# A change to a kernel

A Trainium2 kernel in raw Bass. Each change is traced through the code before it is run; then its result is given, and at the end why.

## The inputs

From the reference program:

~~~python
kernel_name = 'mk_decoder_preln_d2_seqx_r4_d52c7d'
~~~

The reference program's inputs, by name, type and shape:

~~~text
x: float32 [2, 1024, 256]
ctx_1024: float32 [2, 64, 256]
L0_attn_Wq: float32 [256, 1024]
L0_attn_Wkv: float32 [256, 2048]
L0_attn_Wo: float32 [1024, 256]
L0_attn_bo: float32 [256]
L0_attn_rel_emb: float32 [32, 16]
L0_xattn_Wq: float32 [256, 512]
L0_xattn_Wk: float32 [256, 512]
L0_xattn_Wv: float32 [256, 512]
L0_xattn_Wo: float32 [512, 256]
L0_xattn_bo: float32 [256]
L0_ffn_norm_weight: float32 [256]
L0_ffn_gate_weight: bfloat16 [8, 256]
L0_ffn_gate_bias: bfloat16 [8]
L0_ffn_mlp1_weight: bfloat16 [8, 512, 256]
L0_ffn_mlp1_bias: bfloat16 [8, 512]
L0_ffn_mlp2_weight: bfloat16 [8, 256, 256]
L0_ffn_mlp2_bias: bfloat16 [8, 256]
L1_attn_la_wqs: float32 [16, 256, 64]
L1_attn_la_wks: float32 [16, 256, 64]
L1_attn_la_wvs: float32 [16, 256, 64]
L1_attn_la_pw: float32 [1024, 256]
L1_attn_la_pb: float32 [256]
L1_attn_la_g: float32 [256]
L1_attn_la_b: float32 [256]
L1_attn_lf_w1: float32 [256, 1024]
L1_attn_lf_b1: float32 [1024]
L1_attn_lf_w2: float32 [1024, 256]
L1_attn_lf_b2: float32 [256]
L1_attn_lf_g: float32 [256]
L1_attn_lf_b: float32 [256]
L1_attn_sa_wqs: float32 [16, 256, 64]
L1_attn_sa_wks: float32 [16, 256, 64]
L1_attn_sa_wvs: float32 [16, 256, 64]
L1_attn_sa_pw: float32 [1024, 256]
L1_attn_sa_pb: float32 [256]
L1_attn_sa_g: float32 [256]
L1_attn_sa_b: float32 [256]
L1_attn_pf_w1: float32 [256, 1024]
L1_attn_pf_b1: float32 [1024]
L1_attn_pf_w2: float32 [1024, 256]
L1_attn_pf_b2: float32 [256]
L1_attn_pf_g: float32 [256]
L1_attn_pf_b: float32 [256]
L1_xattn_W_qa: float32 [8, 256, 256]
L1_xattn_b_qa: float32 [8, 256]
L1_xattn_W_ka: float32 [8, 256, 256]
L1_xattn_b_ka: float32 [8, 256]
L1_xattn_W_va: float32 [8, 256, 256]
L1_xattn_b_va: float32 [8, 256]
L1_xattn_W_qt: float32 [8, 256, 256]
L1_xattn_b_qt: float32 [8, 256]
L1_xattn_W_kt: float32 [8, 256, 256]
L1_xattn_b_kt: float32 [8, 256]
L1_xattn_W_vt: float32 [8, 256, 256]
L1_xattn_b_vt: float32 [8, 256]
L1_xattn_W_o: float32 [8, 256, 256]
L1_xattn_b_o: float32 [8, 256]
L1_xattn_W_ffn: float32 [8, 256, 256]
L1_xattn_b_ffn: float32 [8, 256]
L1_xattn_gamma: float32 [8, 256]
L1_xattn_beta: float32 [8, 256]
L1_xattn_gating_factor: float32 [8]
L1_ffn_Wg: float32 [256, 8]
L1_ffn_A: float32 [8, 256, 16]
L1_ffn_B: float32 [8, 16, 256]
~~~

## The kernel

This version passes the check below. Parts that the changes do not touch are left out, as marked.

~~~python
import math
from contextlib import ExitStack, contextmanager
import numpy as np
import concourse.bass as bass
from concourse import mybir
F32 = mybir.dt.float32
F32R = mybir.dt.float32r
BF16 = mybir.dt.bfloat16
ALU = mybir.AluOpType
ACT = mybir.ActivationFunctionType
AX = mybir.AxisListType
P = 128
D = 256
KC = D // P
# ... lines 15 to 18 left out
NCH = N // CH
PT = 2
CP = PT * P
NP = N // CP
# ... lines 23 to 25 left out
HP = H0 // 2
# ... lines 27 to 29 left out
E0, I0 = 8, 256
LIMIT, ALPHA = 7.0, 1.702
SEG = 32
FF = 1024
EH, EHD = 8, 32
# ... lines 35 to 51 left out
        self.sig, self.banks, self.units = sig, banks, units
        self.at = {u: i for i, u in enumerate(units)}
# ... lines 54 to 75 left out
def over_tiles(ap, n):
    return ap.unsqueeze(1).broadcast_to([ap.shape[0], n, ap.shape[1]])
def norm_buffers(sb, name, tiles=PT):
    return sb(f"{name}_st", [P, tiles, 6]), sb(f"{name}_mv", [P, tiles, 2]), sb(f"{name}_rs", [P, tiles])
def norm_stats(v, sig, ln, s, x, buffers):
    st, mv, _ = buffers
# ... lines 82 to 99 left out
def norm_apply(v, sig, ln, s, x, out, buffers):
    _, mv, rs = buffers
    v.wait_ge(sig(f"{ln}_rstd"), s + 1)
    for t in range(rs.shape[1]):
        v.tensor_scalar(out[:, t, :], x[:, t, :], mv[:, t, 0:1], rs[:, t:t + 1],
                        ALU.subtract, ALU.mult).then_inc(sig(f"{ln}_h"), 1)
def halves(bank):
    return bank.rearrange("p (m n) -> p m n", m=2)
def tiles_of(bank):
    return bank.rearrange("p (t d) -> p t d", t=PT)
def part_columns(pe, sig, banks, stage, n, rows, ident, dt=F32):
    bank = banks.take(pe, stage, n)
    if dt != F32:
        bank = bank.bitcast(dt)
# ... lines 114 to 119 left out
        bank = banks.take(pe, stage, s * (count // 2) + u)
# ... lines 121 to 126 left out
def part_rows(pe, sig, banks, stage, n, cols, weight, pieces, width=D):
    bank = banks.take(pe, stage, n)
# ... lines 129 to 138 left out
        bank = banks.take(pe, stage, s * (count // 2) + u)
# ... lines 140 to 147 left out
    bank = banks.take(pe, stage, n)
# ... lines 149 to 165 left out
def top_two_weights(v, sig, name, chain, rev, w, combine, s):
    m, eq, mark, one, two, rest, c = w["m"], w["eq"], w["mark"], w["one"], w["two"], w["rest"], w["c"]
    revb = over_tiles(rev[:, :], PT)
    chain(v.tensor_tensor(eq[:, :, :], rest[:, :, :], spread(m[:, 1, :], E0), ALU.is_equal))
    chain(v.tensor_tensor(eq[:, :, :], eq[:, :, :], revb, ALU.mult))
    chain(v.tensor_reduce(mark[:, :], eq[:, :, :], AX.X, ALU.max))
    chain(v.tensor_tensor(two[:, :, :], revb, spread(mark[:, :], E0), ALU.is_equal))
    v.wait_ge(sig(f"{name}_exp"), s + 1)
    chain(v.tensor_scalar(c[:, 1, :], w["e"][:, :], 1.0, None, ALU.add))
    chain(v.reciprocal(c[:, 1, :], c[:, 1, :]))
    chain(v.tensor_tensor(c[:, 2, :], c[:, 1, :], w["e"][:, :], ALU.mult))
    chain(v.tensor_tensor(one[:, :, :], one[:, :, :], spread(c[:, 1, :], E0), ALU.mult))
    chain(v.tensor_tensor(two[:, :, :], two[:, :, :], spread(c[:, 2, :], E0), ALU.mult))
    v.tensor_tensor(combine[:, :, :], one[:, :, :], two[:, :, :], ALU.add).then_inc(sig(f"{name}_combine"), 1)
def top_two_act(a, sig, name, w, s):
    a.wait_ge(sig(f"{name}_gap"), s + 1)
    a.activation(w["e"][:, :], w["c"][:, 3, :], ACT.Exp).then_inc(sig(f"{name}_exp"), 1)
# ... lines 183 to 185 left out
            "two": sb(f"{name}_two", [P, PT, E0]), "rest": sb(f"{name}_rest", [P, PT, E0]),
            "c": sb(f"{name}_c", [P, 4, PT])}
def prepare(nc, A, S, K, psum, hT, raw, W):
    ident, identb, mhalf = K["ident"], K["identb"], K["mhalf"]
    with ExitStack() as ctx:
        sig = Signals(nc, ctx, "s")
        def sb(name, shape, dt=F32):
            return ctx.enter_context(nc.sbuf_tensor(f"s_{name}", shape, dt))
# ... lines 194 to 203 left out
        gate = sb("gate", [P, 1])
# ... lines 205 to 207 left out
        units = [(c, k) for c in range(NCH) for k in range(KC)]
        empty = [(1, "table_out", 4), (2, "table_out", 4), (3, "table_out", 4), (4, "kb_out", 2),
                 (5, "bv_out", 1), (6, "ek_out", 4), (7, "ek_out", 8), (0, "ev_out", 1)]
        with nc.Block() as block:
# ... lines 212 to 322 left out
            def _(v):
# ... lines 324 to 337 left out
                for s in range(2):
# ... lines 339 to 346 left out
                    for hd in range(4):
                        rows = slice(hd * EHD, (hd + 1) * EHD)
# ... lines 349 to 362 left out
def self_attention(nc, A, S, K, psum):
    ident = K["ident"]
    with ExitStack() as ctx:
        def sb(name, shape, dt=F32):
            return ctx.enter_context(nc.sbuf_tensor(f"a_{name}", shape, dt))
# ... lines 368 to 373 left out
        GS = 2 * GQ // P
# ... lines 375 to 379 left out
        RING, SUMS = 4, 3 * GS
        sm = sb("sm", [P, RING, T])
        mn, rsum = sb("mn", [P, SUMS]), sb("rsum", [P, SUMS])
# ... lines 383 to 391 left out
        NU = len(proj)
# ... lines 393 to 417 left out
        def project_act(a, sig, n, b, bank):
# ... lines 419 to 422 left out
            for hl in range(2):
                rows = slice(hl * DH, (hl + 1) * DH)
# ... lines 425 to 429 left out
        def project_dve(v, sig, n, b, bank):
# ... lines 431 to 437 left out
            else:
                v.wait_ge(sig("proj_hi"), n // NU * 4 + n % NU + 1)
                for hl in range(2):
                    rows = slice(hl * DH, (hl + 1) * DH)
# ... lines 442 to 449 left out
        def project_pool(g, sig, n, b, parts=(KH, KL)):
# ... lines 451 to 488 left out
        sig = Signals(nc, ctx, "a")
# ... lines 490 to 500 left out
        with nc.Fori(0, HP // 2) as turn_no, turn(nc, sig) as block:
            @block.sync
            def _(sp):
# ... lines 504 to 517 left out
                for r in range(2):
                    sp.wait_ge(sig(f"st{r}"), 16 * NG // 2)
            @block.tensor
            def _(pe):
# ... lines 522 to 542 left out
                def values(g, part):
# ... lines 544 to 552 left out
                    for kt in range(part * per, (part + 1) * per):
                        for hl in range(2):
                            rows = slice(hl * DH, (hl + 1) * DH)
                            last = pe.matmul(bank_o[rows, 0:GQ], V[:, b, kt, rows], pT[:, g % 2, hl, kt, :],
                                             start=kt == 0, stop=kt == KT - 1)
                    if part == GS - 1:
                        pe.wait_ge(sig("inverse"), g + 1)
                        for i in range(GS):
                            t, hl = i // 2, i % 2
                            at = GS * g % SUMS + i
# ... lines 563 to 584 left out
            def _(a):
                def exps(n):
                    a.wait_ge(sig("biased"), n + 1)
                    at = n % SUMS
                    if n >= SUMS:
                        a.wait_ge(sig("o_ps"), n // GS - 2)
                    a.activation(sm[:, n % RING, :], sm[:, n % RING, :], ACT.Exp, scale=-1.0,
                                 bias=mn[:, at:at + 1], accum_out=rsum[:, at:at + 1]).then_inc(sig("exps"), 1)
                def spread_inverse(g):
# ... lines 594 to 596 left out
                    a.activation(inv[:, :], bank_o[:, GQ:2 * GQ], ACT.Copy).then_inc(sig("inv_out"), 1)
                exps(0)
                for n in range(NS):
# ... lines 600 to 604 left out
                    a.activation(probs(n, 0), psum[:, 4, :].rearrange("p (k q) -> p k q", k=4), ACT.Copy).then_inc(sig("pT_act"), 1)
# ... lines 606 to 617 left out
            def _(v):
                def biased(n):
# ... lines 620 to 625 left out
                    at = n % SUMS
                    v.tensor_tensor_reduce(out=sm[:, n % RING, :], in0=scores_bank(n), in1=strip[:, j, hl, qt * P:qt * P + T],
                                           scale=1.0, scalar=HUGE, op0=ALU.add, op1=ALU.min,
                                           accum_out=mn[:, at:at + 1]).then_inc(sig("biased"), 1)
                def normed(g):
                    v.wait_ge(sig("inv_out"), g + 1)
                    if g >= 2:
                        v.wait_ge(sig(f"st{g % 2}"), 16 * (g // 2))
                    v.tensor_tensor(o[:, g % 2, :], bank_o[:, 0:GQ], inv[:, :], ALU.mult).then_inc(sig("o_out"), 1)
# ... lines 635 to 666 left out
def start(nc, have, rows, weights, zeros=None):
    with nc.Block() as block:
        @block.sync
        def _(sp):
            for s, part in enumerate(rows):
                for dst, src in part:
                    sp.dma_start(dst, src).then_inc(have(f"rows{s}"), 16)
        @block.scalar
        def _(a):
            for name, dst, src in weights:
                a.dma_start(dst, src).then_inc(have(name), 16)
# ... lines 678 to 681 left out
def cross_and_mixture(nc, A, S, K, psum):
    ident, identb, mhalf, rev = K["ident"], K["identb"], K["mhalf"], K["rev"]
    with ExitStack() as ctx:
        sig, have = Signals(nc, ctx, "b"), Signals(nc, ctx, "bw")
        def sb(name, shape, dt=F32):
            return ctx.enter_context(nc.sbuf_tensor(f"b_{name}", shape, dt))
        wo, bwq, bwo = sb("wo", [P, HP, D]), sb("wq", [P, KC, 512]), sb("bwo", [P, 4, D])
        w1 = sb("w1", [P, KC, E0 * 2 * I0], BF16)
        w2b, w2 = sb("w2b", [P, E0, KC, D], BF16), sb("w2", [P, E0, KC, D], F32R)
        gw, gb = sb("gw", [P, KC, E0], BF16), sb("gb", [P, E0], BF16)
        b1b, b1 = sb("b1b", [P, E0, 2, KC], BF16), sb("b1", [P, E0, 2, KC])
        b2b, b2 = sb("b2b", [E0, D], BF16), sb("b2", [E0, D])
# ... lines 694 to 700 stand in the diff
        qT, bo = sb("qT", [P, 4, CP]), sb("bo", [P, 4, CP])
# ... lines 702 to 713 stand in the diff
        act_hi, act_lo = sb("act_hi", [P, 2, KC, CP], F32R), sb("act_lo", [P, 2, KC, CP], F32R)
# ... lines 715 to 738 stand in the diff
            return [(oT[:, r, :, :], S["oT"][:, :, tok].rearrange("h p n -> p h n")),
                    (x[:, r, :, :], A["x"][tok, :].rearrange("(t p) d -> p t d", p=P)),
                    (kb[:, r, :], S["kb"][s, :, :]),
                    (vb[:, r, :], S["vb"][s, :, :])]
        def loaded(eng, s):
            if s < 2:
                eng.wait_ge(have(f"rows{s}"), 16 * 4)
            else:
                eng.wait_ge(sig(f"ld{s % 2}"), 16 * 4 * (s // 2))
        start(nc, have, [inputs(0), inputs(1)],
              [("wo", wo[:, :, :], A["a_wo"]), ("bias", bo_a[:, :], A["a_bo"]), ("bias", bo_b[:, :], A["b_bo"]),
               ("wq", bwq[:, :, :], A["b_wq"]), ("bwo", bwo[:, :, :], A["b_wo"]),
               ("w2b", w2b[:, :, :, :], A["m_w2"]), ("w2b", b1b[:, :, :, :], A["m_b1"]), ("w2b", b2b[:, :], A["m_b2"]),
               ("gate", nw[:, :], A["m_nw"]), ("gate", gw[:, :, :], A["m_gw"]), ("gate", gb[:, :], A["m_gb"]), ("w1", w1[:, :, :], A["m_w1"])])
        with turn(nc, sig) as block:
            @block.sync
            def _(sp):
                def fetch(s):
                    sp.wait_ge(sig("ay_out"), s - 1)
                    sp.wait_ge(sig("bv_ps"), 2 * (s - 1))
                    for dst, src in inputs(s):
                        sp.dma_start(dst, src).then_inc(sig(f"ld{s % 2}"), 16)
                def store(s):
                    r = s % 2
                    sp.wait_ge(sig("x3"), s + 1)
                    sp.dma_start(S["x3"][s * CP:(s + 1) * CP, :].rearrange("(t p) d -> p t d", p=P),
                                 x3[:, r, :, :]).then_inc(sig(f"st{r}"), 16)
                    grid = S["x3p"].rearrange("(b i s t l) d -> b s l i t d", b=B, i=SEG, s=BP, t=PT)
# ... lines 767 to 776 stand in the diff
            def _(pe):
                def attention(stage, s):
                    r = s % 2
                    if stage == "ay":
                        loaded(pe, s)
                        pe.wait_ge(have("wo"), 16)
                        part_rows(pe, sig, banks, "ay", s, oT[:, r, :, :], wo, HP)
                    elif stage == "bT":
                        pe.wait_ge(sig("bn_h"), PT * (s + 1))
                        part_columns(pe, sig, banks, "bT", s, h, ident)
                    elif stage == "bq":
                        pe.wait_ge(sig("bT_out"), s + 1)
                        pe.wait_ge(have("wq"), 16)
                        part_projected(pe, sig, banks, "bq", s, bwq, hT, 4)
                    elif stage == "bs":
                        pe.wait_ge(sig("bq_out"), 2 * (s + 1))
                        bank = banks.take(pe, "bs", s)
# ... lines 794 to 799 left out
                    elif stage == "bp":
                        pe.wait_ge(sig("b_probs"), s + 1)
                        bank = banks.take(pe, "bp", s)
                        for t in range(PT):
                            last = pe.transpose(bank[:, t * P:(t + 1) * P],
                                                pr[:, t * XH:(t + 1) * XH, :].rearrange("p g k -> p (g k)"), ident[:, :])
                        last.then_inc(sig("bp_ps"), 1)
                    elif stage == "bv":
                        pe.wait_ge(sig("bp_out"), s + 1)
                        for u in range(2):
                            bank = banks.take(pe, "bv", 2 * s + u)
# ... lines 811 to 814 left out
                    elif stage == "by":
                        pe.wait_ge(sig("bv_out"), 2 * (s + 1))
                        pe.wait_ge(have("bwo"), 16)
                        part_rows(pe, sig, banks, "by", s, bo, bwo, 4)
                def gating(stage, s):
                    if stage == "mT":
                        pe.wait_ge(sig("m_normed"), PT * (s + 1))
                        part_columns(pe, sig, banks, "mT", s, nr, identb, dt=BF16)
                    elif stage == "mg":
                        pe.wait_ge(sig("mT_out"), s + 1)
                        pe.wait_ge(have("gate"), 16 * 3)
# ... lines 826 to 846 stand in the diff
                    for part in range(2):
                        bank = banks.take(pe, "m1", 2 * (s * E0 + e) + part)
# ... lines 849 to 855 stand in the diff
                    n = s * E0 + e
                    pe.wait_ge(sig("m_lo"), n + 1)
                    bank = banks.take(pe, "m2", n)
                    parts = [(half, k) for half in (act_hi, act_lo) for k in range(KC)]
                    for t in range(PT):
                        for i, (half, k) in enumerate(parts):
# ... lines 862 to 877 stand in the diff
                    n = s * E0 + e
                    a.wait_ge(sig("m_gate"), n + 1)
                    if n >= ER:
                        a.wait_ge(sig("m_gs"), n - ER + 1)
                    a.activation(sg[:, n % ER, :, :], gate[:, n % ER, :, :], ACT.Sigmoid, scale=ALPHA).then_inc(sig("m_sig"), 1)
                def high(s, e):
                    n = s * E0 + e
                    a.wait_ge(sig("m_act"), n + 1)
# ... lines 886 to 938 stand in the diff
                    n = s * E0 + e
# ... lines 940 to 983 stand in the diff
                def clipped(s, e):
                    n = s * E0 + e
                    v.wait_ge(sig("m1_ps"), 2 * n + 1)
                    if n >= ER:
                        v.wait_ge(sig("m_gs"), n - ER + 1)
                        v.wait_ge(sig("m_act"), n - ER + 1)
                    for m in range(KC):
                        last = v.tensor_scalar(gate[:, n % ER, m, :], banks("m1", 2 * n)[:, m * CP:(m + 1) * CP],
                                               b1[:, e, 0, m:m + 1], LIMIT, ALU.add, ALU.min)
                    last.then_inc(sig("m_gate"), 1)
                    v.wait_ge(sig("m1_ps"), 2 * n + 2)
                    for m in range(KC):
                        last = v.tensor_scalar(lin[:, n % ER, m, :], banks("m1", 2 * n + 1)[:, m * CP:(m + 1) * CP],
                                               b1[:, e, 1, m:m + 1], LIMIT + 1.0, ALU.add, ALU.min)
                    last.then_inc(sig("m1_out"), 2)
                def activated(s, e):
                    n = s * E0 + e
                    v.wait_ge(sig("m_gs"), n + 1)
                    v.wait_ge(sig("m1_out"), 2 * (n + 1))
                    if n >= 2:
                        v.wait_ge(sig("m_lo"), n - 1)
                    v.scalar_tensor_tensor(act[:, e % 2, :, :], lin[:, n % ER, :, :], 1.0 - LIMIT, gs[:, n % ER, :, :],
                                           ALU.max, ALU.mult).then_inc(sig("m_act"), 1)
                def weighted(s, e):
                    n = s * E0 + e
                    v.wait_ge(sig("m2_ps"), n + 1)
# ... lines 1010 to 1063 stand in the diff
                        chain(v.tensor_reduce(mx[:, :], sc, AX.X, ALU.max))
                        if s:
# ... lines 1066 to 1096 stand in the diff
                        v.tensor_scalar(b1[:, :, 1, :], b1b[:, :, 1, :], 1.0, None, ALU.add)
                        v.tensor_copy(w2[:, :, :, :], w2b[:, :, :, :]).then_inc(sig("wide"), 1)
# ... lines 1099 to 1112 stand in the diff
    src = S["x3"] if normed_first else S["a2p"]
    with ExitStack() as ctx:
        sig, have = Signals(nc, ctx, ph), Signals(nc, ctx, f"{ph}w")
        def sb(name, shape, dt=F32):
            return ctx.enter_context(nc.sbuf_tensor(f"{ph}_{name}", shape, dt))
        wqkv = sb("wqkv", [P, 3, 2, KC, H0 * DH], F32R)
        pw, w1, w2 = sb("pw", [P, 2, HP, D], F32R), sb("w1", [P, 2, KC, FF], F32R), sb("w2", [P, FF // P, D])
# ... lines 1120 to 1122 left out
        STORES = 16 * (P // SEG if normed_first else 1)
# ... lines 1124 to 1128 left out
        pr = sb("pr", [P, 2, H0, SEG])
# ... lines 1130 to 1133 left out
        split = [("wq", wqkv[:, 0, :, :, :], qT), ("wk", wqkv[:, 1, :, :, :], kT), ("wv", wqkv[:, 2, :, :, :], val),
                 ("pw", pw, h1), ("w1", w1, h1)]
# ... lines 1136 to 1138 left out
        units = []
# ... lines 1140 to 1159 left out
        banks = Banks(sig, [psum[:, i, :] for i in range(8)], units)
# ... lines 1161 to 1163 left out
        def loaded(eng, s):
            if s < 2:
                eng.wait_ge(have(f"rows{s}"), 16)
            else:
                eng.wait_ge(sig(f"ld_x{s % 2}"), 16 * (s // 2))
# ... lines 1169 to 1172 left out
        with turn(nc, sig) as block:
            @block.sync
            def _(sp):
                def fetch(s):
# ... lines 1177 to 1181 left out
                    dst, rows = rows_in(s)
                    sp.dma_start(dst, rows).then_inc(sig(f"ld_x{s % 2}"), 16)
# ... lines 1184 to 1189 left out
                def store(s):
                    sp.wait_ge(sig("result"), s + 1)
                    if normed_first:
                        grid = S["a2p"].rearrange("(b i s t l) d -> b s l i t d", b=B, i=SEG, s=BP, t=PT)
                        for l in range(P // SEG):
                            sp.dma_start(grid[s // BP, s % BP, l, :, :, :],
                                         w[l * SEG:(l + 1) * SEG, :, :]).then_inc(sig("st"), 16)
                    else:
                        sp.dma_start(S["x4p"][s * CP:(s + 1) * CP, :].rearrange("(t p) d -> p t d", p=P),
                                     w[:, :, :]).then_inc(sig("st"), 16)
                sp.wait_ge(sig("w_lo"), 4)
                sp.dma_start(whole(w1, h1), A[f"{ph}_w1"]).then_inc(have("w1"), 16)
# ... lines 1202 to 1210 left out
                sp.wait_ge(sig("st"), STORES * NP)
            @block.tensor
            def _(pe):
# ... lines 1214 to 1241 left out
                for s in range(NP + 1):
# ... lines 1243 to 1279 left out
                    if back:
                        pe.wait_ge(sig("f1_out"), 4 * s)
                        pe.wait_ge(have("w2"), 16)
# ... lines 1283 to 1401 left out
            def _(v):
# ... lines 1403 to 1449 left out
                def outputs(s, which):
                    for i in which:
                        v.wait_ge(sig("do_hi"), 4 * s + i + 1)
                        at = (slice(4 * (i % 2), 4 * (i % 2) + 4), slice(i // 2 * P, (i // 2 + 1) * P))
# ... lines 1454 to 1510 left out
def context_and_low_rank(nc, A, S, K, psum, out):
    ident, mhalf, rev = K["ident"], K["mhalf"], K["rev"]
    with ExitStack() as ctx:
        sig, have = Signals(nc, ctx, "e"), Signals(nc, ctx, "ew")
        def sb(name, shape, dt=F32):
            return ctx.enter_context(nc.sbuf_tensor(f"e_{name}", shape, dt))
        wq = sb("wq", [P, 4, KC, D])
        bq = sb("bq", [P, 4, KC])
# ... lines 1519 to 1531 left out
        NU = PT * KC
# ... lines 1533 to 1536 left out
        lg, comb = sb("lg", [P, PT, E0]), sb("comb", [P, PT, E0])
        two = top_two_buffers(sb, "top")
        hw, hwT = sb("hw", [P, PT, E0 * R]), sb("hwT", [P, 1, CP])
        def order(s):
            every = [("es", s, n) for n in range(NU)] + [
                ("eT", s + 1, 0), ("ey", s - 1, 0), ("fT", s - 2, 0), ("eq", s + 1, 0), ("eq", s + 1, 1),
                ("eq", s + 1, 2), ("ep", s, 0), ("fl", s - 2, 0), ("ep", s, 1), ("eq", s + 1, 3), ("gT", s - 1, 0), ("ep", s, 2), ("ep", s, 3),
                ("ew", s - 1, 0), ("eo", s, 0), ("fh", s - 2, 0), ("eo", s, 1), ("fo", s - 2, 0)]
            return [(stage, p, n) for stage, p, n in every if 0 <= p < NP]
        every_step = range(-1, NP + 2)
        per = {"eq": 4, "es": NU, "ep": NU, "eo": KC}
        units = [(stage, p * per.get(stage, 1) + n) for s in every_step for stage, p, n in order(s)]
        banks = Banks(sig, [psum[:, i, :] for i in range(8)], units)
# ... lines 1550 to 1554 left out
        with turn(nc, sig) as block:
# ... lines 1556 to 1566 left out
            def _(pe):
                def attention(stage, s, i):
# ... lines 1569 to 1691 left out
            def _(g):
                chain = Chain(g, sig("g_chain"))
                def first_sum(s):
                    g.wait_ge(sig("en_h"), PT * (s + 1))
                    g.wait_ge(have("vec"), 16)
                    if s >= HR:
                        g.wait_ge(sig("ey_out"), s - HR + 1)
                    g.tensor_tensor(hb[:, s % HR, :, :], h[:, :, :], over_tiles(vec[:, 0, :], PT), ALU.add).then_inc(sig("h_bo"), 1)
# ... lines 1700 to 1840 left out
def program(nc, A, out):
# ... lines 1842 to 1848 left out
    with ExitStack() as ctx:
        K = {name: ctx.enter_context(nc.sbuf_tensor(name, shape, dt))
# ... lines 1851 to 1866 left out
def _tables():
# ... lines 1868 to 1883 left out
    return {"hot": hot, "posT": _pieces(sinus.T), "e_kcs": rotary(np.tile(np.arange(NKEY), B)), "e_cs": rotary(strided),
            "ident": np.eye(P, dtype=f32), "eye": np.tile(np.eye(SEG, dtype=f32), (P // SEG, 1)),
            "rev": np.tile(np.arange(E0, 0, -1, dtype=f32), (P, 1))}
# ... lines 1887 to 1898 left out
        ws, bs = [], []
# ... lines 1900 to 1948 left out
~~~

## The check

Each version is built for the chip and then run in the instruction-level simulator with its race detector on. The run must end, and the outputs must be finite and agree with the reference within bounds. A version can fail by a data race, a semaphore race, a deadlock, NaN or inf, wrong values, a read of memory that it has not written, or a refusal by the build. The simulator fills memory that was never written with NaN and refuses most reads of bytes that still belong to an earlier tile.

## Change 1, to the kernel above

~~~diff
--- before.py
+++ after.py
@@ -694,7 +694,8 @@
         bo_a, bo_b, nw = sb("bo_a", [P, D]), sb("bo_b", [P, D]), sb("nw", [P, D])
         x, oT = sb("x", [P, 2, PT, D]), sb("oT", [P, 2, HP, CP])
         kb, vb = sb("kb", [P, 2, 4 * 2 * WK]), sb("vb", [P, 2, 512])
-        x2, x3 = sb("x2", [P, 2, PT, D]), sb("x3", [P, 2, PT, D])
+        XR = 3
+        x2, x3 = sb("x2", [P, XR, PT, D]), sb("x3", [P, 2, PT, D])
         x1, h = sb("x1", [P, PT, D]), sb("h", [P, PT, D])
         hT = sb("hT", [P, KC, CP])
         bn, mn = norm_buffers(sb, "bn"), norm_buffers(sb, "mn")
@@ -702,12 +703,12 @@
         G = PT * XH
         pr, mx = sb("pr", [P, G, WK]), sb("mx", [P, G])
         pT = sb("pT", [P, CP])
-        xc, nr, nT = sb("xc", [P, PT, D], BF16), sb("nr", [P, PT, D], BF16), sb("nT", [P, KC, CP], BF16)
+        xc, nr, nT = sb("xc", [P, 2, PT, D], BF16), sb("nr", [P, PT, D], BF16), sb("nT", [P, 2, KC, CP], BF16)
         ss, junk = sb("ss", [P, PT]), sb("junk", [P, PT, D])
-        lg, comb = sb("lg", [P, PT, E0], BF16), sb("comb", [P, PT, E0])
+        lg, comb = sb("lg", [P, PT, E0], BF16), sb("comb", [P, 2, PT, E0])
         lgf = sb("lgf", [P, PT, E0])
         two = top_two_buffers(sb, "top")
-        cT = sb("cT", [E0, CP])
+        cT = sb("cT", [E0, 2, CP])
         ER = 3
         gate, lin, sg, gs = (sb(n, [P, ER, KC, CP]) for n in ("gate", "lin", "sg", "gs"))
         act = sb("act", [P, 2, KC, CP])
@@ -715,24 +716,24 @@
         acc, accb = sb("acc", [P, PT, D]), sb("accb", [P, PT, D], BF16)
         mo = sb("mo", [P, PT, D], BF16)
         def order(s):
-            front, back = s < NP, s > 0
-            every = [("ay", 0), ("mT", 1), ("mg", 1), ("up", 0), ("up", 1), ("bT", 0), ("up", 2), ("mc", 1), ("bq", 0), ("mb", 1),
-                     ("up", 3), ("down", 0), ("bs", 0), ("up", 4), ("down", 1), ("up", 5), ("down", 2), ("up", 6),
-                     ("down", 3), ("bp", 0), ("up", 7), ("down", 4), ("bv", 0), ("down", 5), ("by", 0),
-                     ("down", 6), ("down", 7)]
-            return [(stage, n) for stage, n in every
-                    if (back if stage in ("up", "down") or n == 1 and stage[0] == "m" else front)]
+            every = [("ay", s, 0), ("up", s - 2, 0), ("up", s - 2, 1), ("mb", s - 2, 0), ("up", s - 2, 2), ("mT", s - 1, 0),
+                     ("down", s - 2, 0), ("bT", s, 0), ("up", s - 2, 3), ("mg", s - 1, 0), ("bq", s, 0), ("down", s - 2, 1),
+                     ("up", s - 2, 4), ("bs", s, 0), ("down", s - 2, 2), ("up", s - 2, 5), ("down", s - 2, 3), ("up", s - 2, 6),
+                     ("bp", s, 0), ("down", s - 2, 4), ("mc", s - 1, 0), ("up", s - 2, 7), ("bv", s, 0), ("down", s - 2, 5),
+                     ("by", s, 0), ("down", s - 2, 6), ("down", s - 2, 7)]
+            return [(stage, p, n) for stage, p, n in every if 0 <= p < NP]
+        every_step = range(NP + 2)
         units = []
-        for s in range(NP + 1):
-            for stage, n in order(s):
+        for s in every_step:
+            for stage, p, n in order(s):
                 if stage == "up":
-                    units += [("m1", 2 * ((s - 1) * E0 + n) + i) for i in range(2)]
+                    units += [("m1", 2 * (p * E0 + n) + i) for i in range(2)]
                 elif stage == "down":
-                    units += [("m2", (s - 1) * E0 + n)]
+                    units += [("m2", p * E0 + n)]
                 elif stage in ("bq", "bv"):
-                    units += [(stage, 2 * s + i) for i in range(2)]
+                    units += [(stage, 2 * p + i) for i in range(2)]
                 else:
-                    units += [(stage, s - 1 if stage[0] == "m" else s)]
+                    units += [(stage, p)]
         banks = Banks(sig, [psum[:, i, :] for i in range(8)], units)
         def inputs(s):
             r, tok = s % 2, slice(s * CP, (s + 1) * CP)
@@ -767,10 +768,11 @@
                     for l in range(P // SEG):
                         sp.dma_start(grid[s // BP, s % BP, l, :, :, :],
                                      x3[l * SEG:(l + 1) * SEG, r, :, :]).then_inc(sig(f"st{r}"), 16)
-                for s in range(NP):
+                for s in every_step:
                     if s + 2 < NP:
                         fetch(s + 2)
-                    store(s)
+                    if s > 1:
+                        store(s - 2)
                 for r in range(2):
                     sp.wait_ge(sig(f"st{r}"), 16 * (1 + P // SEG) * NP // 2)
             @block.tensor
@@ -826,21 +828,21 @@
                         bank = banks.take(pe, "mg", s)
                         for t in range(PT):
                             for k in range(KC):
-                                last = pe.matmul(bank[:, t * E0:(t + 1) * E0], nT[:, k, t * P:(t + 1) * P], gw[:, k, :],
+                                last = pe.matmul(bank[:, t * E0:(t + 1) * E0], nT[:, s % 2, k, t * P:(t + 1) * P], gw[:, k, :],
                                                  start=k == 0, stop=k == KC - 1)
                         last.then_inc(sig("mg_ps"), 1)
                     elif stage == "mc":
                         pe.wait_ge(sig("m_combine"), s + 1)
                         bank = banks.take(pe, "mc", s)
                         for t in range(PT):
-                            last = pe.transpose(bank[0:E0, t * P:(t + 1) * P], comb[:, t, :], ident[:, :])
+                            last = pe.transpose(bank[0:E0, t * P:(t + 1) * P], comb[:, s % 2, t, :], ident[:, :])
                         last.then_inc(sig("mc_ps"), 1)
                     elif stage == "mb":
                         pe.wait_ge(sig("mc_out"), s + 1)
                         pe.wait_ge(sig("wide"), 1)
                         bank = banks.take(pe, "mb", s)
                         for t in range(PT):
-                            last = pe.matmul(bank[:, t * D:(t + 1) * D], cT[:, t * P:(t + 1) * P], b2[:, :], start=True, stop=True)
+                            last = pe.matmul(bank[:, t * D:(t + 1) * D], cT[:, s % 2, t * P:(t + 1) * P], b2[:, :], start=True, stop=True)
                         last.then_inc(sig("mb_ps"), 1)
                 def up(s, e):
                     pe.wait_ge(have("w1"), 16)
@@ -849,7 +851,7 @@
                         for m in range(KC):
                             at = e * 2 * I0 + part * I0 + m * P
                             for k in range(KC):
-                                last = pe.matmul(bank[:, m * CP:(m + 1) * CP], w1[:, k, at:at + P], nT[:, k, :],
+                                last = pe.matmul(bank[:, m * CP:(m + 1) * CP], w1[:, k, at:at + P], nT[:, s % 2, k, :],
                                                  start=k == 0, stop=k == KC - 1)
                         last.then_inc(sig("m1_ps"), 1)
                 def down(s, e):
@@ -862,16 +864,16 @@
                             last = pe.matmul(bank[:, t * D:(t + 1) * D], half[:, e % 2, k, t * P:(t + 1) * P], w2[:, e, k, :],
                                              start=i == 0, stop=i == len(parts) - 1)
                     last.then_inc(sig("m2_ps"), 1)
-                for s in range(NP + 1):
-                    for stage, n in order(s):
+                for s in every_step:
+                    for stage, p, n in order(s):
                         if stage == "up":
-                            up(s - 1, n)
+                            up(p, n)
                         elif stage == "down":
-                            down(s - 1, n)
+                            down(p, n)
                         elif stage[0] == "m":
-                            gating(stage, s - 1)
+                            gating(stage, p)
                         else:
-                            attention(stage, s)
+                            attention(stage, p)
             @block.scalar
             def _(a):
                 def sigmoid(s, e):
@@ -886,53 +888,61 @@
                     if n >= 2:
                         a.wait_ge(sig("m2_ps"), n - 1)
                     a.activation(act_hi[:, e % 2, :, :], act[:, e % 2, :, :], ACT.Copy).then_inc(sig("m_hi"), 1)
-                for s in range(NP + 1):
-                    front, back = s < NP, s > 0
-                    if back:
-                        p = s - 1
+                for s in every_step:
+                    front, middle, back = s < NP, 0 < s <= NP, s > 1
+                    p, q = s - 1, s - 2
+                    if back:
+                        sigmoid(q, 0)
+                    if middle:
                         a.wait_ge(sig("mT_ps"), s)
-                        if p:
-                            a.wait_ge(sig("m1_ps"), 2 * E0 * p)
-                        a.activation(nT[:, :, :], halves(banks("mT", p).bitcast(BF16)[:, 0:2 * CP]), ACT.Copy).then_inc(sig("mT_out"), 1)
-                        top_two_act(a, sig, "m", two, p)
+                        if p > 1:
+                            a.wait_ge(sig("m1_ps"), 2 * E0 * (p - 1))
+                        a.activation(nT[:, p % 2, :, :], halves(banks("mT", p).bitcast(BF16)[:, 0:2 * CP]), ACT.Copy).then_inc(sig("mT_out"), 1)
+                    if back:
+                        sigmoid(q, 1)
+                        high(q, 0)
                     if front:
                         a.wait_ge(sig("bT_ps"), s + 1)
                         a.activation(hT[:, :, :], halves(banks("bT", s)), ACT.Copy).then_inc(sig("bT_out"), 1)
                     if back:
-                        sigmoid(p, 0)
-                        a.wait_ge(sig("mc_ps"), s)
-                        a.activation(cT[:, :], banks("mc", p)[0:E0, 0:CP], ACT.Copy).then_inc(sig("mc_out"), 1)
-                        sigmoid(p, 1)
-                        sigmoid(p, 2)
-                        high(p, 0)
+                        sigmoid(q, 2)
+                        high(q, 1)
                     if front:
                         for u in range(2):
                             a.wait_ge(sig("bq_ps"), 2 * s + u + 1)
                             a.activation(qT[:, 2 * u:2 * u + 2, :], halves(banks("bq", 2 * s + u)), ACT.Copy,
                                          scale=DH ** -0.5).then_inc(sig("bq_out"), 1)
                     if back:
-                        sigmoid(p, 3)
-                        high(p, 1)
+                        sigmoid(q, 3)
+                        high(q, 2)
+                    if middle:
+                        top_two_act(a, sig, "m", two, p)
                     if front:
                         a.wait_ge(sig("bs_out"), s + 1)
                         a.activation(pr[:, :, :], pr[:, :, :], ACT.Exp).then_inc(sig("b_exp"), 1)
                     if back:
-                        for e in (4, 5, 6):
-                            sigmoid(p, e)
-                            high(p, e - 2)
+                        for e in (4, 5):
+                            sigmoid(q, e)
+                            high(q, e - 1)
+                    if middle:
+                        a.wait_ge(sig("mc_ps"), s)
+                        if p > 1:
+                            a.wait_ge(sig("mb_ps"), p - 1)
+                        a.activation(cT[:, p % 2, :], banks("mc", p)[0:E0, 0:CP], ACT.Copy).then_inc(sig("mc_out"), 1)
                     if front:
                         a.wait_ge(sig("bp_ps"), s + 1)
                         a.activation(pT[:, :], banks("bp", s)[:, 0:CP], ACT.Copy).then_inc(sig("bp_out"), 1)
                     if back:
-                        sigmoid(p, 7)
-                        high(p, 5)
+                        sigmoid(q, 6)
+                        high(q, 5)
                     if front:
                         for u in range(2):
                             a.wait_ge(sig("bv_ps"), 2 * s + u + 1)
                             a.activation(bo[:, 2 * u:2 * u + 2, :], halves(banks("bv", 2 * s + u)), ACT.Copy).then_inc(sig("bv_out"), 1)
                     if back:
-                        high(p, 6)
-                        high(p, 7)
+                        sigmoid(q, 7)
+                        high(q, 6)
+                        high(q, 7)
             @block.gpsimd
             def _(g):
                 def low(s, e):
@@ -940,44 +950,56 @@
                     g.wait_ge(sig("m_hi"), n + 1)
                     g.tensor_tensor(act_lo[:, e % 2, :, :], act[:, e % 2, :, :], act_hi[:, e % 2, :, :].bitcast(F32),
                                     ALU.subtract).then_inc(sig("m_lo"), 1)
-                def gated(s, es):
-                    for e in es:
-                        n = s * E0 + e
-                        g.wait_ge(sig("m_sig"), n + 1)
-                        if n >= ER:
-                            g.wait_ge(sig("m_act"), n - ER + 1)
-                        g.tensor_tensor(gs[:, n % ER, :, :], gate[:, n % ER, :, :], sg[:, n % ER, :, :], ALU.mult).then_inc(sig("m_gs"), 1)
-                        if e >= 2:
-                            low(s, e - 2)
-                for s in range(NP + 1):
-                    front, back = s < NP, s > 0
-                    p, r = s - 1, s % 2
-                    if back:
+                def gated(s, e):
+                    n = s * E0 + e
+                    g.wait_ge(sig("m_sig"), n + 1)
+                    if n >= ER:
+                        g.wait_ge(sig("m_act"), n - ER + 1)
+                    g.tensor_tensor(gs[:, n % ER, :, :], gate[:, n % ER, :, :], sg[:, n % ER, :, :], ALU.mult).then_inc(sig("m_gs"), 1)
+                def first_sum(s):
+                    loaded(g, s)
+                    g.tensor_tensor(x[:, s % 2, :, :], x[:, s % 2, :, :], over_tiles(bo_a[:, :], PT), ALU.add).then_inc(sig("x_bo"), 1)
+                g.wait_ge(have("bias"), 32)
+                first_sum(0)
+                for s in every_step:
+                    front, middle, back = s < NP, 0 < s <= NP, s > 1
+                    p, q = s - 1, s - 2
+                    if middle:
                         norm_rstd(g, sig, "mn", p, mn, mhalf)
+                    if back:
+                        gated(q, 0)
+                    if middle:
                         g.wait_ge(sig("m_ss"), PT * s)
                         g.tensor_scalar(ss[:, :], ss[:, :], 1.0 / D, EPS, ALU.mult, ALU.add).then_inc(sig("m_ms"), 1)
                         g.wait_ge(sig("m_ms"), s)
                         g.tensor_tensor(ss[:, :], ss[:, :], mhalf[:, 0:PT], ALU.pow).then_inc(sig("m_rms"), 1)
                     if front:
-                        loaded(g, s)
-                        g.wait_ge(have("bias"), 32)
-                        g.tensor_tensor(x[:, r, :, :], x[:, r, :, :], over_tiles(bo_a[:, :], PT), ALU.add).then_inc(sig("x_bo"), 1)
                         norm_rstd(g, sig, "bn", s, bn, mhalf)
+                    if back:
+                        gated(q, 1)
+                        low(q, 0)
+                    if front:
                         g.wait_ge(sig("bn_h"), PT * (s + 1))
                         g.tensor_tensor(x1[:, :, :], x1[:, :, :], over_tiles(bo_b[:, :], PT), ALU.add).then_inc(sig("x1_bo"), 1)
                     if back:
-                        gated(p, range(0, 4))
+                        for e in (2, 3):
+                            gated(q, e)
+                            low(q, e - 1)
                     if front:
                         g.wait_ge(sig("b_inv"), s + 1)
                         g.tensor_tensor(pr[:, :, :], pr[:, :, :], spread(mx[:, :], WK), ALU.mult).then_inc(sig("b_probs"), 1)
                     if back:
-                        gated(p, range(4, E0))
-                        low(p, E0 - 2)
-                        low(p, E0 - 1)
-                        g.wait_ge(sig("m_out"), s)
-                        if p >= 2:
-                            g.wait_ge(sig(f"st{p % 2}"), 16 * (1 + P // SEG) * (p // 2))
-                        g.tensor_tensor(x3[:, p % 2, :, :], x2[:, p % 2, :, :], mo[:, :, :], ALU.add).then_inc(sig("x3"), 1)
+                        for e in range(4, E0):
+                            gated(q, e)
+                            low(q, e - 1)
+                        low(q, E0 - 1)
+                    if s + 1 < NP:
+                        first_sum(s + 1)
+                    if back:
+                        g.wait_ge(sig("m_out"), p)
+                        if q >= 2:
+                            g.wait_ge(sig(f"st{q % 2}"), 16 * (1 + P // SEG) * (q // 2))
+                        g.tensor_tensor(x3[:, q % 2, :, :], x2[:, q % XR, :, :], mo[:, :, :], ALU.add).then_inc(sig("x3"), 1)
             @block.vector
             def _(v):
                 chain = Chain(v, sig("v_chain"))
@@ -1010,54 +1032,64 @@
                     v.wait_ge(sig("m2_out" if e else "mb_out"), n if e else s + 1)
                     for t in range(PT):
                         last = v.scalar_tensor_tensor(acc[:, t, :], banks("m2", n)[:, t * D:(t + 1) * D],
-                                                      comb[:, t, e:e + 1], acc[:, t, :], ALU.mult, ALU.add)
+                                                      comb[:, s % 2, t, e:e + 1], acc[:, t, :], ALU.mult, ALU.add)
                     last.then_inc(sig("m2_out"), 1)
-                for s in range(NP + 1):
-                    front, back = s < NP, s > 0
-                    p, r = s - 1, s % 2
-                    if back:
-                        rows = x2[:, p % 2, :, :]
+                for s in every_step:
+                    front, middle, back = s < NP, 0 < s <= NP, s > 1
+                    p, q = s - 1, s - 2
+                    if middle:
+                        rows, normed = x2[:, p % XR, :, :], xc[:, p % 2, :, :]
                         norm_stats(v, sig, "mn", p, rows, mn)
-                        norm_apply(v, sig, "mn", p, rows, xc, mn)
+                    if back:
+                        clipped(q, 0)
+                    if middle:
+                        norm_apply(v, sig, "mn", p, rows, normed, mn)
                         for t in range(PT):
                             v.wait_ge(sig("mn_h"), PT * p + t + 1)
                             if p:
                                 v.wait_ge(sig("m_normed"), PT * p)
-                            v.scalar_tensor_tensor(junk[:, t, :], xc[:, t, :], 1.0, xc[:, t, :], ALU.mult, ALU.mult,
+                            v.scalar_tensor_tensor(junk[:, t, :], normed[:, t, :], 1.0, normed[:, t, :], ALU.mult, ALU.mult,
                                                    accum_out=ss[:, t:t + 1]).then_inc(sig("m_ss"), 1)
-                        v.wait_ge(sig("m_rms"), s)
-                        for t in range(PT):
-                            v.scalar_tensor_tensor(nr[:, t, :], xc[:, t, :], ss[:, t:t + 1], nw[:, :],
-                                                   ALU.mult, ALU.mult).then_inc(sig("m_normed"), 1)
                     if front:
                         v.wait_ge(sig("x_bo"), s + 1)
                         v.wait_ge(sig("ay_ps"), s + 1)
                         if s:
                             v.wait_ge(sig("by_out"), s)
-                        v.tensor_tensor(x1[:, :, :], tiles_of(banks("ay", s)), x[:, r, :, :], ALU.add).then_inc(sig("ay_out"), 1)
+                        v.tensor_tensor(x1[:, :, :], tiles_of(banks("ay", s)), x[:, s % 2, :, :], ALU.add).then_inc(sig("ay_out"), 1)
                         v.wait_ge(sig("ay_out"), s + 1)
                         norm_stats(v, sig, "bn", s, x1, bn)
                     if back:
+                        clipped(q, 1)
+                    if middle:
+                        v.wait_ge(sig("m_rms"), s)
+                        if p:
+                            v.wait_ge(sig("mT_ps"), p)
+                        for t in range(PT):
+                            v.scalar_tensor_tensor(nr[:, t, :], normed[:, t, :], ss[:, t:t + 1], nw[:, :],
+                                                   ALU.mult, ALU.mult).then_inc(sig("m_normed"), 1)
+                    if back:
+                        activated(q, 0)
+                    if front:
+                        if s:
+                            v.wait_ge(sig("bT_ps"), s)
+                        norm_apply(v, sig, "bn", s, x1, h, bn)
+                    if back:
+                        clipped(q, 2)
+                        v.wait_ge(sig("mb_ps"), p)
+                        v.tensor_copy(acc[:, :, :], tiles_of(banks("mb", q))).then_inc(sig("mb_out"), 1)
+                        activated(q, 1)
+                        weighted(q, 0)
+                        clipped(q, 3)
+                    if middle:
                         v.wait_ge(sig("mg_ps"), s)
                         v.tensor_tensor(lg[:, :, :], banks("mg", p)[:, 0:PT * E0].rearrange("p (t e) -> p t e", t=PT),
                                         over_tiles(gb[:, :], PT), ALU.add).then_inc(sig("mg_out"), 1)
                         v.wait_ge(sig("mg_out"), s)
                         chain(v.tensor_copy(lgf[:, :, :], lg[:, :, :]))
                         top_two(v, sig, "m", chain, lgf, rev, two)
-                    if front:
-                        if s:
-                            v.wait_ge(sig("bT_ps"), s)
-                        norm_apply(v, sig, "bn", s, x1, h, bn)
-                    if back:
-                        top_two_weights(v, sig, "m", chain, rev, two, comb, p)
-                        v.wait_ge(sig("m_combine"), s)
-                        for e in range(3):
-                            clipped(p, e)
-                        activated(p, 0)
-                        v.wait_ge(sig("mb_ps"), s)
-                        v.tensor_copy(acc[:, :, :], tiles_of(banks("mb", p))).then_inc(sig("mb_out"), 1)
-                        clipped(p, 3)
-                        activated(p, 1)
+                    if back:
+                        activated(q, 2)
+                        weighted(q, 1)
                     if front:
                         v.wait_ge(sig("bs_ps"), s + 1)
                         sc = banks("bs", s)[:, 0:G * WK].rearrange("p (g k) -> p g k", k=WK)
@@ -1066,31 +1098,30 @@
                             v.wait_ge(sig("bp_ps"), s)
                         v.tensor_tensor(pr[:, :, :], sc, spread(mx[:, :], WK), ALU.subtract).then_inc(sig("bs_out"), 1)
                     if back:
-                        weighted(p, 0)
+                        clipped(q, 4)
+                    if middle:
+                        top_two_weights(v, sig, "m", chain, rev, two, comb[:, p % 2, :, :], p)
+                    if back:
+                        activated(q, 3)
+                        weighted(q, 2)
                     if front:
                         v.wait_ge(sig("b_exp"), s + 1)
                         chain(v.tensor_reduce(mx[:, :], pr[:, :, :], AX.X, ALU.add))
                         v.reciprocal(mx[:, :], mx[:, :]).then_inc(sig("b_inv"), 1)
                     if back:
-                        clipped(p, 4)
-                        activated(p, 2)
-                        weighted(p, 1)
-                    if back:
                         for e in range(5, E0):
-                            clipped(p, e)
-                            activated(p, e - 2)
-                            weighted(p, e - 3)
-                        activated(p, E0 - 2)
-                        weighted(p, E0 - 3)
-                        activated(p, E0 - 1)
+                            clipped(q, e)
+                            activated(q, e - 1)
+                            weighted(q, e - 2)
+                        activated(q, E0 - 1)
                     if front:
                         v.wait_ge(sig("x1_bo"), s + 1)
                         v.wait_ge(sig("by_ps"), s + 1)
-                        if s >= 2:
-                            v.wait_ge(sig("x3"), s - 1)
-                        v.tensor_tensor(x2[:, r, :, :], tiles_of(banks("by", s)), x1[:, :, :], ALU.add).then_inc(sig("by_out"), 1)
+                        if s >= XR:
+                            v.wait_ge(sig("x3"), s - XR + 1)
+                        v.tensor_tensor(x2[:, s % XR, :, :], tiles_of(banks("by", s)), x1[:, :, :], ALU.add).then_inc(sig("by_out"), 1)
                         v.wait_ge(sig("by_out"), s + 1)
-                    if not back:
+                    if s == 0:
                         v.wait_ge(have("w2b"), 16 * 3)
                         v.tensor_copy(b2[:, :], b2b[:, :])
                         v.tensor_copy(b1[:, :, 0, :], b1b[:, :, 0, :])
@@ -1099,14 +1130,16 @@
                         v.wait_ge(sig("wide"), 1)
                         v.wait_ge(have("gate"), 16 * 3)
                     if back:
-                        weighted(p, E0 - 2)
-                        weighted(p, E0 - 1)
-                        v.wait_ge(sig("m2_out"), E0 * s)
+                        weighted(q, E0 - 2)
+                        weighted(q, E0 - 1)
+                        v.wait_ge(sig("m2_out"), E0 * p)
                         chain(v.tensor_copy(accb[:, :, :], acc[:, :, :]))
-                        if p:
-                            v.wait_ge(sig("x3"), p)
-                        v.tensor_tensor(mo[:, :, :], xc[:, :, :], accb[:, :, :], ALU.add).then_inc(sig("m_out"), 1)
-                        v.wait_ge(sig("m_out"), s)
+                        if q:
+                            v.wait_ge(sig("x3"), q)
+                        v.tensor_tensor(mo[:, :, :], xc[:, q % 2, :, :], accb[:, :, :], ALU.add).then_inc(sig("m_out"), 1)
+                        v.wait_ge(sig("m_out"), p)
+                    if middle:
+                        v.wait_ge(sig("m_combine"), s)
         have.clear()
 def group_attention(nc, A, S, K, psum, ph, normed_first):
     ident, mhalf, eye = K["ident"], K["mhalf"], K["eye"]
~~~

### Trace

1. Hunks in order.
 - `x2` gets `XR = 3` slots. `xc`, `nT`, `comb` and `cT` get two; `nr`, `ss`, `lg`, `acc`, `mo` stay single.
 - `order` becomes a three-deep pipeline over `every_step = range(NP + 2)`: attention on s, gating on p = s-1, experts on q = s-2. `units` follows.
 - Sync stores s-2.
 - PE indexes `nT`, `comb`, `cT` by `s % 2` and dispatches by tile.
 - ACT, Pool and DVE get new interleavings, with new waits on `m1_ps`, `mb_ps`, `mT_ps`, `x3`. Pool's `first_sum(s + 1)` moves to the end of the previous step.

2. Space and names. Growth per partition is 2048 (`x2`) + 1024 (`xc`) + 1024 (`nT`) + 64 (`comb`) + 1024 (`cT`) = 5184 bytes. The total needs constants on left-out lines. The visible large ones (`w1` 16 KiB, `w2` 16 KiB, `w2b` 8 KiB, the four ER buffers 24 KiB) leave wide room under 208 KiB. `r` is dropped on Pool and DVE, and the printed bodies no longer use it. `normed` and `rows` are set and used only under `middle`. `comb[:, p % 2, :, :]` is three-dimensional, as `combine[:, :, :]` wants.

3. `nT`: ACT writes `nT[:, p % 2]` after `m1_ps >= 2 * E0 * (p - 1)`. For p = 2 that is 16: all ups of tile 0, the slot's last reader. For p = 3 it is 32, tile 1. `mg` of those tiles ran earlier on PE, whose matmuls complete in program order according to the Trainium skill's TensorE page. `up(q, ...)` itself waits only for `w1`. Does it see `mT_out`? `mg` of the same tile, one step earlier on PE, waited `mT_out >= s + 1`, which covers it.

4. `cT` and `comb`. `cT[:, p % 2]` waits `mb_ps >= p - 1`, so mb of tile p-2 is done. `comb[p % 2]` is overwritten by `top_two_weights(p)`. Its old readers are mc(p-2) on PE and weighted(p-2) on DVE. The same DVE step has already passed `v.wait_ge(sig("mb_ps"), p)`, so mb(q) is done, and mc(p-2) precedes it on PE. The weighted reads end under `m2_out >= E0 * p` in the previous step. A new value must be visible to `weighted(q, 0)`: the step ends with `v.wait_ge(sig("m_combine"), s)`, so DVE's unsafe same-engine read-after-write is covered by a semaphore.

5. `x2` with three slots. At s = 3, slot 0 held tile 0. `x3 >= s - XR + 1 = 1` means x3(0) has read it, in Pool's step 2. At s = NP-1 the wait is for x3 of tile NP-4, also one step back. Stats read `x2[p % XR]` after `by_out`, and Pool reads `x2[q % XR]` after `m_out`.

6. `xc`, `ss`, `nr`. `norm_apply(p)` writes `xc[p % 2]`, last read by mo of tile p-2, behind `m_out` at the previous step's end. `ss` is rewritten after `m_normed >= PT * p`. Could `nr` be overwritten while mT(p-1) reads it? The added `mT_ps >= p` closes that. `mo` waits `x3 >= q`, Pool's previous read.

7. Loads. Sync fetches s+2 after `ay_out >= s + 1` and `bv_ps >= 2 * (s + 1)`, so the readers of the slot being overwritten have finished. Pool's `first_sum(s + 1)` needs tile s+1, fetched in sync step s-1 behind store(s-4), whose x3 ran in Pool step s-2. No cycle arises. Stores of NP-2 and NP-1 come at s = NP and NP+1, so the closing `st` counts hold.

8. Deadlock, first trips. At s = 0 only attention runs, and the `s == 0` widening equals the old `not back`. At s = 1, DVE runs stats, apply, ss, ay, nr, bn apply, logits, bs, weights, by. PE runs ay, mT, bT, mg, bq, bs, bp, mc, bv, by. Each PE entry after ay finds its producer earlier on DVE, Pool or ACT.

9. Deadlock, middle trip. The body of `Banks.take` is left out; read as eight rotating banks, unit i needs unit i-8 drained. A full step has 37 units: ay 0, up0 1-2, up1 3-4, mb 5, up2 6-7, mT 8, down0 9, bT 10, up3 11-12, mg 13, bq 14-15, down1 16, up4 17-18, bs 19, down2 20, up5 21-22, down3 23, up6 24-25, bp 26, down4 27, mc 28, up7 29-30, bv 31-32, down5 33, by 34, down6 35, down7 36.
 - mg needs mb out: DVE copies `acc` before the logits.
 - up4 needs weighted 0 and `bT_out`, both before clipped 4.
 - up6 needs weighted 1 and clipped 4, both before clipped 6.
 - mc needs weighted 2, which needs down2, earlier on PE.
 - bv needs weighted 3 and clipped 6; DVE reaches both before weighted 5, which waits for down5 behind bv.
 - down7 needs `mc_out`, on ACT before sigmoid 6.
 - The next up2 needs weighted 6 and 7, from DVE's previous step.

10. Cross-engine order in that trip. ACT's sigmoid 1 sits behind mT(p), which needs nr, which needs `m_rms`, which on Pool follows only gated 0; gated 0 needs only sigmoid 0. Does `top_two_act(p)` block? It follows high 2, which needs activated 2; DVE runs that after `top_two` and before the weights' wait on `m_exp`. Pool's `b_probs` waits `b_inv`; DVE before it needs weighted 2, hence down2, hence low 2, ahead of `b_probs` on Pool. gated 4 follows, and DVE wants it only at activated 4. ACT's cT needs mc behind down4, which needs high 4, already issued on ACT. activated 7 needs sigmoid 7 after bv, and PE reaches bv after up7. No cycle.

11. Last trips. At s = NP the bank indices shift: down1 needs mb out, up5 needs weighted 0, up6 needs mg out and weighted 1, mc needs clipped 4, up7 needs weighted 2 and clipped 5, down6 needs weighted 3. All precede on DVE. At NP+1: up5 needs weighted 0, up6 weighted 1, up7 weighted 2, down7 weighted 3. These also precede.

12. Expert rings. clipped n waits `m_gs` and `m_act` of n-3. The first engines to ask are clipped 3 (activated 0 already run) and clipped 4 (activated 1 run). `activated` waits low of n-2, and `high` waits down of n-2, so the act slots stay safe. `act_lo` inherits that order through `m_hi`. Every new lag of one between clipped and activated stays inside three slots.

13. Single DVE scratch. `two` is reused per p, and the step-end `m_combine` wait covers its last readers. `c[3]`, read by ACT, is covered by the `m_exp` wait. `acc` is refilled after the chained `accb` copy. `x1` is rewritten behind `by_out`, and `h` behind `bT_ps`.

14. Weighing. No fault was met on the printed lines; the arithmetic per tile is unchanged. The riskiest new access is ACT's write of `nT[:, p % 2, :, :]` under running ups of tile q, closed by `a.wait_ge(sig("m1_ps"), 2 * E0 * (p - 1))` and the other parity. What remains is a cycle through the left-out `Banks` code or a hidden wait in `norm_stats` or `top_two`. The forecast is that the version passes.

Verdict before the run: it passes the check (chance of passing: 88 in 100).

### Result

The version passed the check.

## Why change 1 passed

A near version deadlocked:

~~~text
DeadlockException: Deadlock detected!
simulate(): machine quiescent with 7 timeline(s) still parked — deadlock:
  Core 0: SP waits for PL, PL waits for SP.
  The program has branches, so an instruction said to be still to come may never run.
  Core 0: SP is stuck at I-3559 (DMACopy, kernel.py:765): b_x3 (Sem190) is 0 and must be >= 1. PL I-6349 (TensorTensor, kernel.py:1001) would add 1, but comes 1 instruction after I-6347, where PL is stuck; 7 more instructions would add to it.
[cut]
~~~

From that version to this one:

~~~diff
--- before.py
+++ after.py
@@ -769,8 +769,9 @@
                         sp.dma_start(grid[s // BP, s % BP, l, :, :, :],
                                      x3[l * SEG:(l + 1) * SEG, r, :, :]).then_inc(sig(f"st{r}"), 16)
-                for s in range(NP):
+                for s in every_step:
                     if s + 2 < NP:
                         fetch(s + 2)
-                    store(s)
+                    if s > 1:
+                        store(s - 2)
                 for r in range(2):
                     sp.wait_ge(sig(f"st{r}"), 16 * (1 + P // SEG) * NP // 2)
~~~

The easiest place to break is the loop between SP and Pool. Pool's x3 for tile 0 now comes in its step s = 2, and just before it stands `first_sum(s + 1)`, that is `first_sum(3)`, whose `loaded(g, s)` waits for `ld1`. `fetch(3)` raises `ld1`.

In the near version SP ran `fetch(s + 2)` then `store(s)`. After `fetch(2)` it sat in `store(0)` on `sp.wait_ge(sig("x3"), s + 1)`, and `fetch(3)` lay behind that wait. The message agrees: SP's DMACopy finds `b_x3` at 0 where 1 is needed, and Pool is stuck one instruction before the TensorTensor that would raise it. Pool's own wait is cut from the message; it is likely `ld1`.

The passing version has `for s in every_step:` with `if s > 1:` and `store(s - 2)`. `fetch(3)` is issued at s = 1 before any store, needing only `ay_out >= 2` and `bv_ps >= 4`, which tile 1 supplies. In general `fetch(s + 2)` has no store before it later than `store(s - 3)`, whose x3 belongs to Pool step s-1.

The rule comes from the code and the message: each queue here stops at its first unmet wait, so no fetch may stand behind a store whose x3 comes after that fetch's `first_sum` on Pool; storing s-2 ensures this.

On a chip. No chip run of this version is shown, and a pass in the simulator leaves that open.

The trace in hindsight. Step 7 decided it: "fetched in sync step s-1 behind store(s-4), whose x3 ran in Pool step s-2" is the order the near version lacked. Step 14 nonetheless ranked `nT` as riskiest.

Three exclusives in step 10 are false, without effect on the outcome.
- "gated 0 needs only sigmoid 0": from q = 1 on it also waits `m_act >= n - ER + 1`, met in DVE's previous step.
- "follows only gated 0": `norm_rstd` for "mn" also precedes `m_rms` on Pool.
- "only at activated 4": clipped 7 also waits for that `m_gs`, later.

Steps 9 and 11 rested on a guess at the left-out `Banks` code. The result settles that no cycle arises there for these inputs.

To carry over. When a pipeline gains a stage and a load's consumer moves ahead of the late result on one queue, check that the DMA queue does not hold that load behind a store of the same late result.
